# A change to a kernel

A Trainium2 kernel in raw Bass. Each change is traced through the code before it is run; then its result is given, and at the end why.

## The inputs

From the reference program:

~~~python
kernel_name = 'mk_dlrm_tower_d1_rec_r8_35d7d6'
~~~

The reference program's inputs, by name, type and shape:

~~~text
r_dense_t: float32 [512, 256]
ids: int32 [512, 26]
tbl_0: float32 [1000, 64]
tbl_1: float32 [1000, 64]
tbl_2: float32 [1000, 64]
tbl_3: float32 [1000, 64]
tbl_4: float32 [125000, 64]
tbl_5: float32 [1250, 64]
tbl_6: float32 [12500, 64]
tbl_7: float32 [12500, 64]
tbl_8: float32 [1250, 64]
tbl_9: float32 [1250, 64]
tbl_10: float32 [1000, 64]
tbl_11: float32 [125000, 64]
tbl_12: float32 [12500, 64]
tbl_13: float32 [1000, 64]
tbl_14: float32 [1250, 64]
tbl_15: float32 [1250, 64]
tbl_16: float32 [1250, 64]
tbl_17: float32 [125000, 64]
tbl_18: float32 [12500, 64]
tbl_19: float32 [1000, 64]
tbl_20: float32 [1250, 64]
tbl_21: float32 [1250, 64]
tbl_22: float32 [12500, 64]
tbl_23: float32 [1000, 64]
tbl_24: float32 [12500, 64]
tbl_25: float32 [12500, 64]
W_top1: float32 [768, 512]
b_top1: float32 [512]
W_top2: float32 [512, 256]
b_top2: float32 [256]
W_top3: float32 [256, 1]
L0_rec_Wd: float32 [128, 256]
L0_rec_gd: float32 [128]
L0_rec_bd: float32 [128]
L0_rec_Ws: float32 [128, 64]
L0_rec_gs: float32 [128]
L0_rec_bs: float32 [128]
L0_rec_Wsi: float32 [32, 26]
L0_rec_gsi: float32 [32]
L0_rec_bsi: float32 [32]
L0_rec_Wl: float32 [512, 528]
L0_rec_gl: float32 [512]
L0_rec_bl: float32 [512]
~~~

## The kernel

This version passes the check below. Parts that the changes do not touch are left out, as marked.

~~~python
from contextlib import ExitStack
import concourse.bass as bass
import numpy as np
from concourse import mybir
P = 128
BATCH, N_SPARSE, D_SPARSE, D_DENSE = 512, 26, 64, 256
E, PROJ, MAXD, DIMS_IN_USE = 128, 32, 512, 384
H1, H2 = 512, 256
EPS = 1e-5
QUARTERS = 4
QB = BATCH // QUARTERS
UNITS = 8
UB = QB // UNITS
TILES = QB * N_SPARSE // P
PERIOD = TILES // 2
BLOCK = 4
GROUPS = QB // BLOCK
BT = BLOCK * PROJ
BW = BT + BLOCK + 1
HALVES = 2
HB = UB // BLOCK // HALVES
KD = D_DENSE // P
KZ = DIMS_IN_USE // P
KTOP = KZ + KD
K1, K2 = H1 // P, H2 // P
XROWS = 2 * PROJ + 2
QT = P // PROJ
COLUMN_TILES = PROJ // QT
PAIR_TILES = COLUMN_TILES // 2
RELAY = 2
# ... lines 31 to 33 left out
def segments():
    out, col = [], 0
    for u in range(UNITS // 2):
        segs = []
        lo, hi = UB * u, UB * (u + 1)
        for t in range(PERIOD):
            first = max(lo, t * P // N_SPARSE)
# ... lines 41 to 46 left out
CHUNKS = chunk_pairs()
MIX, MIX_COLS = segments()
def pair_rows():
    out = []
    for kt in range(PAIR_TILES):
        for k in range(P):
            p, q = k % PROJ, QT * kt + k // PROJ
            upper = not q < p <= q + PROJ // 2
            out.append((p, q + PROJ // 2 * upper, upper))
    return out
def tower(nc, tables, ids, bases, eye, ws, wsi, owner, gs, bs, dense, wd, gd, bd, wl, wlx, upper, gpq, bpq, fold, foldx, xscale,
# ... lines 58 to 61 left out
    with ctx:
# ... lines 63 to 66 left out
        def sem(name):
            return ctx.enter_context(nc.semaphore(name))
        ids_sb = sb("ids_sb", [P, QUARTERS * TILES], i32)
        bases_sb = sb("bases_sb", [P, QUARTERS * TILES], i32)
        rows_sb = sb("rows_sb", [P, QUARTERS * TILES], i32)
        eye_sb = sb("eye_sb", [P, P])
# ... lines 73 to 93 left out
        tx = sb("tx", [E, 2, UB // BLOCK, BW])
        crossed = sb("crossed", [P, BW, GROUPS])
        pairsT = sb("pairsT", [P, COLUMN_TILES, QB])
        extraT = sb("extraT", [P, QB])
# ... lines 98 to 101 left out
        xstat = sb("xstat", [P, QUARTERS, 6])
        xmv = sb("xmv", [P, QUARTERS, 2])
        xstd = sb("xstd", [P, QUARTERS])
        xrstd = sb("xrstd", [P, QUARTERS])
        xn = sb("xn", [P, QUARTERS, E])
        xT = sb("xT", [E, QUARTERS, BLOCK, GROUPS])
# ... lines 108 to 111 left out
        wl_sb = sb("wl_sb", [P, PAIR_TILES, MAXD])
        wlx_sb = sb("wlx_sb", [PROJ, MAXD])
        wx = sb("wx", [XROWS, MAXD])
        upper_sb = sb("upper_sb", [P, PAIR_TILES], i32)
        gpq_sb = sb("gpq_sb", [P, 2, PAIR_TILES])
        bpq_sb = sb("bpq_sb", [P, 2, PAIR_TILES])
        gg = sb("gg", [P, PAIR_TILES])
        fold_sb = sb("fold_sb", [P, PAIR_TILES, XROWS])
        foldx_sb = sb("foldx_sb", [PROJ, XROWS])
        xscale_sb = sb("xscale_sb", [XROWS, 1])
        w1_sb = sb("w1_sb", [P, KTOP, H1])
        b1_sb = sb("b1_sb", [P, K1])
        w2_sb = sb("w2_sb", [P, K1, H2])
        b2_sb = sb("b2_sb", [P, K2])
        w3_sb = sb("w3_sb", [P, K2])
        gl_sb = sb("gl_sb", [P, KZ])
        bl_sb = sb("bl_sb", [P, KZ])
        wstat = sb("wstat", [P, 6])
        wmv = sb("wmv", [P, 2])
        wstd = sb("wstd", [P, 1])
        wrstd = sb("wrstd", [P, 1])
        zn = sb("zn", [P, DIMS_IN_USE])
        hz = sb("hz", [P, KZ, QB])
        h1 = sb("h1", [P, K1, QB])
        h2 = sb("h2", [P, K2, QB])
        y_all = sb("y_all", [1, QUARTERS, QB])
        pT = bank("pT")
        pY = [bank("pY0"), bank("pY1")]
        pA = [bank("pA0"), bank("pA1")]
        pZ = [bank("pZ0"), bank("pZ1")]
        pW = bank("pW")
# ... lines 143 to 148 left out
        wl_in = sem("wl_in")
# ... lines 150 to 169 left out
        wx_made = sem("wx_made")
        wl_ready = sem("wl_ready")
        gathered = [sem(f"gathered{u}") for u in range(UNITS)]
# ... lines 173 to 178 left out
        yn_ready = sem("yn_ready")
        mixed = sem("mixed")
        y2_ready = sem("y2_ready")
        squared2 = sem("squared2")
        summed2 = sem("summed2")
        std2_ready = sem("std2_ready")
        rstd2_ready = sem("rstd2_ready")
        x_placed = sem("x_placed")
        t_ready = sem("t_ready")
# ... lines 188 to 193 stand in the diff
        link_stats = sem("link_stats")
        link_mean = sem("link_mean")
        link_std = sem("link_std")
        link_rstd = sem("link_rstd")
        z_ready = sem("z_ready")
        z_transposed = sem("z_transposed")
        hz_ready = sem("hz_ready")
        top1_done = sem("top1_done")
# ... lines 202 to 207 stand in the diff
        def after(eng, semaphore, value):
            if not (isinstance(value, int) and value <= 0):
                eng.wait_ge(semaphore, value)
        def run_rounds(eng, step):
            for i in (0, 1):
                for s in range(UNITS):
                    step(i, s)
            with eng.Fori(2, QUARTERS) as i:
                for s in range(UNITS):
                    step(i, s)
            for s in range(LAG_Z):
                step(QUARTERS, s)
        def unit(i, s, lag):
            q, u = (i, s - lag) if s >= lag else (i - 1, s - lag + UNITS)
            if isinstance(i, int) and (q < 0 or q >= QUARTERS):
                return None
            return q, u
# ... lines 225 to 246 stand in the diff
            groups = slice(width * part, width * (part + 1))
            for b4 in samples:
                rows, at = slice(PROJ * b4, PROJ * (b4 + 1)), GROUPS * b4 + width * part
                for j in range(QT):
                    copy(pairsT[PROJ * j:PROJ * (j + 1), :, at:at + width],
                         crossed[rows, PROJ * b4 + j:PROJ * (b4 + 1):QT, groups])
                copy(extraT[0:PROJ, at:at + width], crossed[rows, BT + b4, groups])
                last = copy(extraT[PROJ:2 * PROJ, at:at + width], crossed[rows, BW - 1, groups])
            return last
        @block.gpsimd
        def _(pool):
            pool.wait_ge(rows_ready, 1)
            for q in range(QUARTERS):
                for u in range(UNITS):
                    lo, hi = 2 * CHUNKS[u][0], 2 * CHUNKS[u][1]
                    after(pool, transposed, UNITS * (q - 1) + u + 1)
                    for t in range(lo, hi):
                        c = q * TILES + t
                        nc.gpsimd.indirect_dma_start(
                            emb[:, t, :], None, tables[:, :],
                            bass.IndirectOffsetOnAxis(rows_sb[:, c:c + 1], 0)).then_inc(gathered[u], 16)
        @block.sync
        def _(sp):
            sp.dma_start(ids_sb[:, :], ids).then_inc(ids_in, 16)
            sp.dma_start(bases_sb[:, :], bases).then_inc(ids_in, 16)
            sp.dma_start(dense_sb[:, :, :], dense).then_inc(dense_in, 16)
            sp.dma_start(wd_sb[:, :, :], wd).then_inc(dense_in, 16)
            sp.dma_start(ws_sb[:, :, :], ws).then_inc(ws_in, 16)
            sp.dma_start(eye_sb[:, :], eye).then_inc(ws_in, 16)
            sp.dma_start(wsi_sb[:, :, :], wsi).then_inc(wsi_in, 16)
            sp.dma_start(owner_sb[:, :], owner).then_inc(wsi_in, 16)
            sp.dma_start(gs_sb[:, :], gs).then_inc(gsbs_in, 16)
# ... lines 279 to 297 stand in the diff
            sp.dma_start(bl_sb[:, :], bl).then_inc(top_in, 16)
            for k in range(KTOP):
                sp.dma_start(w1_sb[:, k, :], w1[:, k, :]).then_inc(top_in, 16)
                if k == 2:
                    sp.wait_ge(gathered[4], 16 * 4)
            sp.wait_ge(gathered[5], 16 * 2)
            sp.dma_start(w2_sb[:, :, :], w2).then_inc(top_in, 16)
            sp.dma_start(b2_sb[:, :], b2).then_inc(top_in, 16)
            sp.dma_start(w3_sb[:, :], w3).then_inc(top_in, 16)
            sp.wait_ge(pW_free, QUARTERS + 1)
            sp.dma_start(out, y_all[:, :, :]).then_inc(y_out, 16)
            sp.wait_ge(y_out, 16)
        @block.tensor
        def _(pe):
            def keep_warm(products):
                for _ in range(products):
                    nc.tensor.matmul(pT[:, :], zeros[:, 0:P], zeros[:, :], start=True, stop=True)
            def project_x():
                pe.wait_ge(dense_in, 32)
                for t in range(QUARTERS):
                    for k in range(KD):
                        mm = nc.tensor.matmul(pW[:, E * t:E * (t + 1)], dense_sb[:, k, P * t:P * (t + 1)],
                                              wd_sb[:, k, :], start=k == 0, stop=k == KD - 1)
                mm.then_inc(x_projected, 1)
            def prepare_shift():
                pe.wait_ge(wsi_steps, 3)
                pe.wait_ge(gsbs_in, 32)
                nc.tensor.matmul(pZ[0][:, 0:PROJ], bs_rep[:, :], wsi_sb[0:N_SPARSE, 0, :],
                                 start=True, stop=True).then_inc(shift_made, 1)
            def transpose_x():
                pe.wait_ge(x_normed, 1)
                for t in range(QUARTERS):
                    mm = nc.tensor.transpose(pZ[1][:, P * t:P * (t + 1)], xn[:, t, :], eye_sb[:, :])
                mm.then_inc(x_transposed, 1)
            def sum_x():
                pe.wait_ge(shift_ready, 1)
# ... lines 334 to 345 stand in the diff
                pe.wait_ge(gathered[u], 32 * (hi - lo) * (q + 1))
                after(pe, embT_ready, n)
                for j in range(lo, hi):
                    mm = nc.tensor.transpose(pT[:, P * (j - lo):P * (j - lo + 1)],
                                             emb[:, 2 * j:2 * j + 2, :].rearrange("p t d -> p (t d)"), eye_sb[:, :])
                mm.then_inc(transposed, 1)
            def stage_y(q, u):
                n = UNITS * q + u
                lo, hi = CHUNKS[u]
                pe.wait_ge(embT_ready, n + 1)
                after(pe, yn_ready, n - 1)
                for j in range(hi - lo):
                    mm = nc.tensor.matmul(pY[u % 2][:, 2 * E * j:2 * E * (j + 1)], embT[:, u % 2, P * j:P * (j + 1)],
                                          ws_sb[:, :, :].rearrange("p t e -> p (t e)"), start=True, stop=True)
                mm.then_inc(projected, 1)
            def stage_a(q, u):
                n = UNITS * q + u
                pe.wait_ge(yn_ready, n + 1)
                if isinstance(q, int) and q == 0 and u < len(MIX):
                    pe.wait_ge(mix_ready, u + 1)
                after(pe, y2_ready, n - 1)
                segs = MIX[u % len(MIX)]
                for t, first, count, col in segs:
                    tile = PERIOD * (u // len(MIX)) + t
                    mm = nc.tensor.matmul(
                        pA[u % 2][:, PROJ * first:PROJ * (first + count)], yn[:, tile, :],
                        mix_sb[:, col // PROJ:col // PROJ + count, :].rearrange("p b c -> p (b c)"),
                        start=t == segs[0][0], stop=t == segs[-1][0], skip_group_check=True)
                mm.then_inc(mixed, 1)
            def stage_z(q, u):
                n = UNITS * q + u
                pe.wait_ge(t_ready, n + 1)
                pe.wait_ge(x_placed, n + 1)
                if isinstance(q, int) and n == 0:
                    pe.wait_ge(sx_ready, 1)
                for h in range(HALVES):
                    after(pe, cross_copied, HALVES * (n - 1) + h + 1)
                    for j in range(HB):
                        block_tx = tx[:, u % 2, HB * h + j]
                        mm = nc.tensor.matmul(pZ[h][:, BW * j:BW * (j + 1)], block_tx[:, 0:BT],
# ... lines 386 to 407 stand in the diff
                pe.wait_ge(top_in, TOP_LOADS)
                for c in range(lo, hi):
                    for k in range(KTOP):
                        rhs = hz[:, k, :] if k < KZ else dense_sb[:, k - KZ, bass.ts(q, QB)]
                        mm = nc.tensor.matmul(pW[:, QB * c:QB * (c + 1)], w1_sb[:, k, P * c:P * (c + 1)], rhs,
                                              start=k == 0, stop=k == KTOP - 1)
                if hi == K1:
                    mm.then_inc(top1_done, 1)
            def top2(q):
                pe.wait_ge(h1_ready, q + 1)
                for c in range(K2):
                    for k in range(K1):
                        mm = nc.tensor.matmul(pW[:, QB * c:QB * (c + 1)], w2_sb[:, k, P * c:P * (c + 1)], h1[:, k, :],
                                              start=k == 0, stop=k == K1 - 1)
                mm.then_inc(top2_done, 1)
            def top3(q):
                pe.wait_ge(h2_ready, q + 1)
                for k in range(K2):
                    mm = nc.tensor.matmul(pW[0:1, 0:QB], w3_sb[:, k:k + 1], h2[:, k, :],
                                          start=k == 0, stop=k == K2 - 1)
                mm.then_inc(top3_done, 1)
            def step(i, s):
                first = isinstance(i, int) and i == 0
                if (at := unit(i, s, LAG_Z)):
                    stage_z(*at)
                if not first and (at := unit(i, s, 0)):
# ... lines 434 to 436 left out
                if (at := quarter(i, s, TRANSPOSE)):
                    transpose_z(*at)
                for when, lo, hi in LINKS:
                    if (at := quarter(i, s, when)):
                        link(*at, lo, hi)
                for when, lo, hi in TOP1:
                    if (at := quarter(i, s, when)):
                        top1(*at, lo, hi)
                if (at := quarter(i, s, TOP2)):
                    top2(*at)
                if (at := quarter(i, s, TOP3)):
                    top3(*at)
                if first and s == 0:
                    prepare_shift()
                if first and s == 2:
                    transpose_x()
                if first and s == 3:
# ... lines 454 to 488 stand in the diff
            pe.wait_ge(zeros_ready, 1)
            keep_warm(WARM_START)
            project_x()
            pe.wait_ge(ws_in, 32)
            pe.wait_ge(ws_steps, 3)
            run_rounds(pe, step)
            finish()
        @block.scalar
        def _(act):
            def root_x():
                act.wait_ge(x_stats, 2 * QUARTERS)
                act.activation(xstd[:, :], xmv[:, :, 1], ACT.Sqrt, bias=eps[:, :]).then_inc(x_std, 1)
            def make_sx():
                act.wait_ge(sx_made, 1)
                act.activation(sx[:, :], pZ[0][0:1, :], ACT.Copy).then_inc(sx_ready, 1)
            def scale_wl(k):
                act.wait_ge(gg_ready, 1)
                act.wait_ge(wx_made, 1)
                act.activation(wl_sb[:, k, :], wl_sb[:, k, :], ACT.Copy, scale=gg[:, k:k + 1]).then_inc(wl_ready, 1)
            def copy_embT(q, u):
                n = UNITS * q + u
                w = P * (CHUNKS[u][1] - CHUNKS[u][0])
                act.wait_ge(transposed, n + 1)
                after(act, projected, n - 1)
                act.activation(embT[:, u % 2, 0:w], pT[:, 0:w], ACT.Copy).then_inc(embT_ready, 1)
            def square1(q, u):
                n = UNITS * q + u
                w = 2 * (CHUNKS[u][1] - CHUNKS[u][0])
                act.wait_ge(projected, n + 1)
                after(act, std1_ready, n - 1)
# ... lines 519 to 521 left out
            def root1(q, u):
                n = UNITS * q + u
                w = 2 * (CHUNKS[u][1] - CHUNKS[u][0])
                act.wait_ge(summed1, n + 1)
                after(act, rstd1_ready, n - 1)
                act.activation(std1[:, u % 2, 0:w], ss1[:, u % 2, 0:w], ACT.Sqrt, bias=eps[:, :],
                               scale=1.0 / E).then_inc(std1_ready, 1)
            def square2(q, u):
                n = UNITS * q + u
                act.wait_ge(y2_ready, n + 1)
                after(act, summed2, n - 1)
                act.activation(sq2[:, u % 2], y2[:, u % 2], ACT.Square).then_inc(squared2, 1)
            def root2(q, u):
                n = UNITS * q + u
                act.wait_ge(summed2, n + 1)
                after(act, rstd2_ready, n - 1)
                act.activation(std2[:, u % 2], ss2[:, u % 2], ACT.Sqrt, bias=eps[:, :],
                               scale=1.0 / PROJ).then_inc(std2_ready, 1)
            def copy_cross(q, u):
                n = UNITS * q + u
                for h in range(HALVES):
# ... lines 543 to 548 stand in the diff
                                   ACT.Copy).then_inc(cross_copied, 1)
            def root_link(q):
                act.wait_ge(link_mean, q + 1)
                act.activation(wstd[:, :], wmv[:, 1:2], ACT.Sqrt, bias=eps[:, :]).then_inc(link_std, 1)
            def copy_hz(q):
                act.wait_ge(z_transposed, q + 1)
                act.wait_ge(top_in, TOP_LOADS)
                for k in range(KZ):
                    a = act.activation(hz[:, k, :], pW[:, QB * k:QB * (k + 1)], ACT.Identity, bias=bl_sb[:, k:k + 1],
                                       scale=gl_sb[:, k:k + 1])
                a.then_inc(hz_ready, 1)
            def relu1(q):
                act.wait_ge(top1_done, q + 1)
                for c in range(K1):
                    a = act.activation(h1[:, c, :], pW[:, QB * c:QB * (c + 1)], ACT.Relu, bias=b1_sb[:, c:c + 1])
                a.then_inc(h1_ready, 1)
            def relu2(q):
                act.wait_ge(top2_done, q + 1)
                for c in range(K2):
                    a = act.activation(h2[:, c, :], pW[:, QB * c:QB * (c + 1)], ACT.Relu, bias=b2_sb[:, c:c + 1])
                a.then_inc(h2_ready, 1)
            def step(i, s):
                first = isinstance(i, int) and i == 0
                if (at := unit(i, s, LAG_Y)):
                    copy_embT(*at)
                if first and s == 1:
                    root_x()
                if (at := unit(i, s, LAG_Y2)):
                    square2(*at)
                if (at := unit(i, s, LAG_Z)):
                    copy_cross(*at)
                if (at := unit(i, s, LAG_Y)):
                    square1(*at)
                    root1(*at)
                if first and s == 4:
# ... lines 584 to 589 stand in the diff
                    copy_hz(*at)
                if (at := quarter(i, s, TOP1[-1][0])):
                    relu1(*at)
                if (at := quarter(i, s, TOP2)):
# ... lines 594 to 610 stand in the diff
            act.wait_ge(consts_ready, 1)
            act.activation(std2[:, 0, 0:1], eps[:, :], ACT.Sqrt)
            run_rounds(act, step)
            finish()
        @block.vector
        def _(dve):
            V = nc.vector
            def prepare():
                V.memset(zeros[:, :], 0.0).then_inc(zeros_ready, 1)
                V.memset(ones[:, :], 1.0)
                V.memset(tx[:, :, :, BW - 1:BW], 1.0)
                V.memset(extraT[2 * PROJ:3 * PROJ, :], 1.0).then_inc(relaid, 1)
                V.memset(eps[:, :], EPS).then_inc(consts_ready, 1)
                dve.wait_ge(ids_in, 32)
                V.tensor_tensor(rows_sb[:, :], ids_sb[:, :], bases_sb[:, :], ALU.add).then_inc(rows_ready, 1)
                dve.wait_ge(ws_in, 32)
                V.tensor_reduce(ws_mean[:, :], ws_sb[:, :, :], AX.X, ALU.add).then_inc(ws_steps, 1)
                dve.wait_ge(ws_steps, 1)
                V.tensor_scalar(ws_mean[:, :], ws_mean[:, :], 1.0 / E, None, ALU.mult).then_inc(ws_steps, 1)
                dve.wait_ge(ws_steps, 2)
                V.tensor_tensor(ws_sb[:, :, :], ws_sb[:, :, :], ws_mean[:, :, None].broadcast_to([P, 2, E]),
                                ALU.subtract).then_inc(ws_steps, 1)
            def centre_wsi():
                dve.wait_ge(wsi_in, 32)
                V.tensor_reduce(wsi_mean[:, :], wsi_sb[:, :, :], AX.X, ALU.add).then_inc(wsi_steps, 1)
                dve.wait_ge(wsi_steps, 1)
                V.tensor_scalar(wsi_mean[:, :], wsi_mean[:, :], 1.0 / PROJ, None, ALU.mult).then_inc(wsi_steps, 1)
                dve.wait_ge(wsi_steps, 2)
                V.tensor_tensor(wsi_sb[:, :, :], wsi_sb[:, :, :],
                                wsi_mean[:, :, None].broadcast_to([P, PERIOD, PROJ]), ALU.subtract).then_inc(wsi_steps, 1)
            def spread_mix(u):
                dve.wait_ge(wsi_steps, 3)
                for t, first, count, col in MIX[u]:
                    blocks = slice(col // PROJ, col // PROJ + count)
                    v = V.tensor_tensor(mix_sb[:, blocks, :], wsi_sb[:, t:t + 1, :].broadcast_to([P, count, PROJ]),
                                        owner_sb[:, blocks, None].broadcast_to([P, count, PROJ]), ALU.mult)
                v.then_inc(mix_ready, 1)
            def stats_x():
                dve.wait_ge(x_projected, 1)
                for t in range(QUARTERS):
                    V.bn_stats(xstat[:, t, :], pW[:, E * t:E * (t + 1)]).then_inc(x_stats, 1)
                dve.wait_ge(x_stats, QUARTERS)
                for t in range(QUARTERS):
                    V.bn_aggr(xmv[:, t, :], xstat[:, t, :]).then_inc(x_stats, 1)
            def norm_x():
                dve.wait_ge(x_std, 1)
                V.reciprocal(xrstd[:, :], xstd[:, :]).then_inc(x_rstd, 1)
                dve.wait_ge(x_rstd, 1)
                for t in range(QUARTERS):
                    v = V.tensor_scalar(xn[:, t, :], pW[:, E * t:E * (t + 1)], xmv[:, t, 0:1], xrstd[:, t:t + 1],
                                        ALU.subtract, ALU.mult)
                v.then_inc(x_normed, 1)
            def affine_x():
                dve.wait_ge(gdbd_in, 32)
                dve.wait_ge(x_transposed, 1)
                V.tensor_scalar(xT[:, :, :, :].rearrange("e q b g -> e (q b g)"), pZ[1][:, :], gd_sb[:, :],
                                bd_sb[:, :], ALU.mult, ALU.add).then_inc(x_ready, 1)
            def make_shift():
                dve.wait_ge(shift_made, 1)
                dve.wait_ge(gsbs_in, 32)
                V.tensor_copy(shift[:, :], pZ[0][:, 0:PROJ]).then_inc(shift_ready, 1)
            def fold_link():
                dve.wait_ge(wl_in, 16 * (PAIR_TILES + 7))
                V.tensor_tensor(gg[:, :], gpq_sb[:, 0, :], gpq_sb[:, 1, :], ALU.mult).then_inc(gg_ready, 1)
                V.scalar_tensor_tensor(fold_sb[:, :, XROWS - 1], bpq_sb[:, 0, :], float(E), bpq_sb[:, 1, :],
                                       ALU.mult, ALU.mult).then_inc(fold_ready, 1)
            def scale_link():
                dve.wait_ge(wx_made, 1)
                V.tensor_scalar(wx[:, :], pW[0:XROWS, :], xscale_sb[:, :], None, ALU.mult).then_inc(pW_free, 1)
            def invert1(q, u):
                n = UNITS * q + u
                w = 2 * (CHUNKS[u][1] - CHUNKS[u][0])
                dve.wait_ge(std1_ready, n + 1)
                after(dve, yn_ready, n - 1)
                V.reciprocal(rstd1[:, u % 2, 0:w], std1[:, u % 2, 0:w]).then_inc(rstd1_ready, 1)
            def norm1(q, u):
                n = UNITS * q + u
                lo, hi = 2 * CHUNKS[u][0], 2 * CHUNKS[u][1]
                w = hi - lo
                dve.wait_ge(rstd1_ready, n + 1)
                after(dve, mixed, n - UNITS + 2)
                V.tensor_tensor(yn[:, lo:hi, :], pY[u % 2][:, 0:w * E].rearrange("p (t e) -> p t e", e=E),
                                rstd1[:, u % 2, 0:w, None].broadcast_to([P, w, E]), ALU.mult).then_inc(yn_ready, 1)
            def affine2(q, u):
                n = UNITS * q + u
                dve.wait_ge(mixed, n + 1)
                after(dve, squared2, n - 1)
                after(dve, t_ready, n - 1)
                V.scalar_tensor_tensor(y2[:, u % 2], pA[u % 2][:, :].rearrange("e (b c) -> e b c", c=PROJ),
                                       gs_sb[:, :], shift[:, None, :].broadcast_to([E, UB, PROJ]),
                                       ALU.mult, ALU.add).then_inc(y2_ready, 1)
            def sum2(q, u):
                n = UNITS * q + u
                dve.wait_ge(squared2, n + 1)
                after(dve, std2_ready, n - 1)
                V.tensor_reduce(ss2[:, u % 2], sq2[:, u % 2], AX.X, ALU.add).then_inc(summed2, 1)
            def invert2(q, u):
                n = UNITS * q + u
                dve.wait_ge(std2_ready, n + 1)
                after(dve, t_ready, n - 1)
                V.reciprocal(rstd2[:, u % 2], std2[:, u % 2]).then_inc(rstd2_ready, 1)
            def place_x(q, u):
                n = UNITS * q + u
                after(dve, cross_done, HALVES * (n - 1))
                g = (UB // BLOCK) * u
                V.tensor_copy(tx[:, u % 2, :, BT:BT + BLOCK],
                              xT[:, q, :, g:g + UB // BLOCK].rearrange("e b g -> e g b")
                              if isinstance(q, int) else
                              xT[:, bass.ds(q, 1), :, g:g + UB // BLOCK].rearrange("e o b g -> e (o g) b")
                              ).then_inc(x_placed, 1)
            def norm2(q, u):
                n = UNITS * q + u
                dve.wait_ge(rstd2_ready, n + 1)
                V.tensor_tensor(tx[:, u % 2, :, 0:BT].rearrange("e g (b c) -> e g b c", b=BLOCK),
                                y2[:, u % 2].rearrange("e (g b) c -> e g b c", b=BLOCK),
                                rstd2[:, u % 2].rearrange("e (g b) -> e g b", b=BLOCK)[:, :, :, None]
                                .broadcast_to([E, UB // BLOCK, BLOCK, PROJ]), ALU.mult).then_inc(t_ready, 1)
# ... lines 728 to 737 stand in the diff
                V.copy_predicated(pairsT[:, 0:PAIR_TILES, :],
                                  upper_sb[:, :, None].broadcast_to([P, PAIR_TILES, QB]),
# ... lines 740 to 753 stand in the diff
                y_q = y_all[:, q, :] if isinstance(q, int) else y_all[:, bass.ds(q, 1), :].rearrange("o q b -> o (q b)")
                V.tensor_scalar(y_q, pW[0:1, 0:QB], 1.0, None, ALU.mult).then_inc(pW_free, 1)
            def step(i, s):
                first = isinstance(i, int) and i == 0
                if first and s == 0:
                    stats_x()
# ... lines 760 to 769 stand in the diff
                    affine2(*at)
# ... lines 771 to 776 stand in the diff
                    norm2(*at)
                if (at := unit(i, s, LAG_Y2)):
                    sum2(*at)
                if first and s < len(MIX) - 1:
                    spread_mix(s + 1)
                for when, part, samples in RELAYS:
                    if (at := quarter(i, s, when)):
                        relay_on_dve(*at, part, samples)
                if (at := quarter(i, s, OVERLAY)):
                    overlay(*at)
                if (at := quarter(i, s, LINKED)):
                    link_norm(*at)
                if (at := quarter(i, s, TOP3)):
                    copy_y(*at)
            prepare()
# ... lines 792 to 801 stand in the diff
    from concourse.bass_utils import run_bass_kernel_spmd
    a = {name: np.asarray(value) for name, value in inputs.items()}
    tables = [a[f"tbl_{n}"] for n in range(N_SPARSE)]
    f32 = a["W_top1"].dtype
    starts = np.cumsum([0] + [t.shape[0] for t in tables[:-1]]).astype(np.int32)
    bases = np.tile(starts, BATCH).reshape(QUARTERS * TILES, P).T
    ids = a["ids"].reshape(QUARTERS * TILES, P).T
    ws = np.zeros((P, 2, E), f32)
# ... lines 810 to 812 left out
    for u, segs in enumerate(MIX):
        for t, first, count, col in segs:
            for b in range(count):
                sample = (t * P + np.arange(P)) // N_SPARSE
                owner[:, col // PROJ + b] = sample == UB * u + first + b
    dense = a["r_dense_t"].reshape(QUARTERS, GROUPS, BLOCK, KD, P).transpose(4, 3, 0, 2, 1).reshape(P, KD, BATCH)
    wd = a["L0_rec_Wd"].T.reshape(KD, P, E).transpose(1, 0, 2)
    wl = np.zeros((PAIR_TILES * P, MAXD), f32)
    gpq = np.zeros((2, PAIR_TILES * P), f32)
    bpq = np.zeros((2, PAIR_TILES * P), f32)
    fold = np.zeros((PAIR_TILES * P, XROWS), f32)
    g, b = a["L0_rec_gsi"], a["L0_rec_bsi"]
    for r, (p, q, upper) in enumerate(pair_rows()):
        if not (upper and p == q - PROJ // 2):
            hi, lo = max(p, q), min(p, q)
            wl[r] = a["L0_rec_Wl"][:, (hi + 1) * hi // 2 + lo + 1]
            gpq[:, r] = g[p], g[q]
            bpq[:, r] = b[p], b[q]
            fold[r, PROJ + p], fold[r, PROJ + q] = b[q], b[p]
    upper = np.array([u for _, _, u in pair_rows()], np.int32).reshape(PAIR_TILES, P).T
    wlx = a["L0_rec_Wl"][:, [(p + 1) * p // 2 for p in range(PROJ)]].T
    foldx = np.zeros((PROJ, XROWS), f32)
# ... lines 835 to 839 left out
    arrays = {
        "tables": np.concatenate(tables), "ids": ids, "bases": bases, "eye": np.eye(P, dtype=f32), "ws": ws,
        "wsi": wsi, "owner": owner, "gs": a["L0_rec_gs"][:, None], "bs": a["L0_rec_bs"][None, :], "dense": dense, "wd": wd,
        "gd": a["L0_rec_gd"][:, None], "bd": a["L0_rec_bd"][:, None], "wl": k_tiles(wl), "wlx": wlx, "upper": upper,
        "gpq": gpq.reshape(2, PAIR_TILES, P).transpose(2, 0, 1), "bpq": bpq.reshape(2, PAIR_TILES, P).transpose(2, 0, 1),
        "fold": k_tiles(fold), "foldx": foldx, "xscale": xscale,
        "w1": k_tiles(np.concatenate([a["W_top1"][:DIMS_IN_USE], a["W_top1"][MAXD:]])),
        "b1": k_tiles(a["b_top1"]), "w2": k_tiles(a["W_top2"]), "b2": k_tiles(a["b_top2"]),
        "w3": k_tiles(a["W_top3"])[:, :, 0],
        "gl": k_tiles(a["L0_rec_gl"][:DIMS_IN_USE]), "bl": k_tiles(a["L0_rec_bl"][:DIMS_IN_USE]),
# ... lines 850 to 853 left out
    out = nc.dram_tensor("out_y", (1, QUARTERS, QB), mybir.dt.float32, kind="ExternalOutput").ap()
# ... lines 855 to 857 left out
    return y.reshape(QUARTERS, BLOCK, GROUPS).transpose(0, 2, 1).reshape(BATCH, 1)
~~~

## The check

Each version is built for the chip and then run in the instruction-level simulator with its race detector on. The run must end, and the outputs must be finite and agree with the reference within bounds. A version can fail by a data race, a semaphore race, a deadlock, NaN or inf, wrong values, a read of memory that it has not written, or a refusal by the build. The simulator fills memory that was never written with NaN and refuses most reads of bytes that still belong to an earlier tile.

## Change 1, to the kernel above

~~~diff
--- before.py
+++ after.py
@@ -188,6 +188,7 @@
         cross_done = sem("cross_done")
         cross_copied = sem("cross_copied")
         relaid = sem("relaid")
+        relaid_act = sem("relaid_act")
         extra_ready = sem("extra_ready")
         overlaid = sem("overlaid")
         linked = sem("linked")
@@ -202,6 +203,9 @@
         h1_ready = sem("h1_ready")
         top2_done = sem("top2_done")
         h2_ready = sem("h2_ready")
+        hz_by_dve = sem("hz_by_dve")
+        h1_by_dve = sem("h1_by_dve")
+        h2_by_dve = sem("h2_by_dve")
         top3_done = sem("top3_done")
         pW_free = sem("pW_free")
         y_out = sem("y_out")
@@ -225,22 +229,29 @@
         def quarter(i, s, when):
             if s != when[1] or isinstance(i, int) and not 0 <= i - when[0] < QUARTERS:
                 return None
+            if isinstance(i, int) and i == QUARTERS and when > TRANSPOSE:
+                return None
             return (i - when[0],)
         TOP_LOADS = 16 * (KTOP + 6)
         LAG_Y, LAG_YN, LAG_A, LAG_Y2, LAG_T, LAG_Z = 1, 2, 2, 3, 4, 5
         RELAYS = [((1, 1), 0, (0,)), ((1, 2), 0, (1,)), ((1, 3), 0, (2,)), ((1, 4), 0, (3,)),
-                  ((1, 5), 1, (0, 1)), ((1, 6), 1, (2, 3))]
+                  ((1, 5), 1, (0, 1)), ((1, 6), 1, (2,))]
+        ACT_RELAY = (1, 6), 1, (3,)
         OVERLAY = (1, 6)
         LINKS = [((1, 7), 0, PAIR_TILES // 2), ((2, 0), PAIR_TILES // 2, PAIR_TILES)]
         LINKED = LINKS[-1][0]
         TRANSPOSE = (2, 1)
-        TOP1 = [((2, 2), 0, K1 // 2), ((2, 3), K1 // 2, K1)]
-        TOP2 = (2, 4)
-        TOP3 = (2, 5)
-        WARM_START, WARM_RELAY, WARM_NORM = 5, 3, 1
+        TOP1 = [((2, 2), 0, 1), ((2, 3), 1, 3), ((2, 4), 3, K1)]
+        TOP2 = (2, 5)
+        TOP3 = (2, 6)
+        WARM_START = 4
         LAST = QUARTERS - 1
-        ACT_SAMPLES = (3,)
         TOP1_BANKS, TOP2_BANKS = [*pY, *pA], pZ
+        HZ_ON_ACT = 1
+        def is_last(q):
+            return isinstance(q, int) and q == LAST
+        def link_bank(q):
+            return pT if is_last(q) else pW
         block = ctx.enter_context(nc.Block())
         def relay(copy, part, samples):
             width = GROUPS // RELAY
@@ -279,19 +290,19 @@
             sp.dma_start(bs_rep[:, :], bs.broadcast_to([N_SPARSE, E])).then_inc(gsbs_in, 16)
             sp.dma_start(gd_sb[:, :], gd).then_inc(gdbd_in, 16)
             sp.dma_start(bd_sb[:, :], bd).then_inc(gdbd_in, 16)
-            sp.wait_ge(gathered[0], 16 * 4)
-            sp.dma_start(wl_sb[:, 0, :], wl[:, 0, :]).then_inc(wl_in, 16)
-            sp.dma_start(wl_sb[:, 1, :], wl[:, 1, :]).then_inc(wl_in, 16)
-            sp.dma_start(fold_sb[:, :, :], fold).then_inc(wl_in, 16)
-            sp.wait_ge(gathered[1], 16 * 4)
-            sp.dma_start(wl_sb[:, 2, :], wl[:, 2, :]).then_inc(wl_in, 16)
-            sp.dma_start(wl_sb[:, 3, :], wl[:, 3, :]).then_inc(wl_in, 16)
-            sp.dma_start(wlx_sb[:, :], wlx).then_inc(wl_in, 16)
-            sp.dma_start(upper_sb[:, :], upper).then_inc(wl_in, 16)
             sp.dma_start(gpq_sb[:, :, :], gpq).then_inc(wl_in, 16)
             sp.dma_start(bpq_sb[:, :, :], bpq).then_inc(wl_in, 16)
             sp.dma_start(foldx_sb[:, :], foldx).then_inc(wl_in, 16)
             sp.dma_start(xscale_sb[:, :], xscale).then_inc(wl_in, 16)
+            sp.wait_ge(gathered[0], 16 * 4)
+            sp.dma_start(fold_sb[:, :, :], fold).then_inc(wl_in, 16)
+            sp.dma_start(wl_sb[:, 0, :], wl[:, 0, :]).then_inc(wl_in, 16)
+            sp.dma_start(wl_sb[:, 1, :], wl[:, 1, :]).then_inc(wl_in, 16)
+            sp.dma_start(wl_sb[:, 2, :], wl[:, 2, :]).then_inc(wl_in, 16)
+            sp.wait_ge(gathered[1], 16 * 4)
+            sp.dma_start(wl_sb[:, 3, :], wl[:, 3, :]).then_inc(wl_in, 16)
+            sp.dma_start(wlx_sb[:, :], wlx).then_inc(wl_in, 16)
+            sp.dma_start(upper_sb[:, :], upper).then_inc(wl_in, 16)
             sp.wait_ge(gathered[3], 16 * 4)
             sp.dma_start(b1_sb[:, :], b1).then_inc(top_in, 16)
             sp.dma_start(gl_sb[:, :], gl).then_inc(top_in, 16)
@@ -334,12 +345,13 @@
                 pe.wait_ge(x_ready, 1)
                 nc.tensor.matmul(pZ[0][0:1, :], ones[:, :], xT[:, :, :, :].rearrange("e q b g -> e (q b g)"),
                                  start=True, stop=True).then_inc(sx_made, 1)
-            def prepare_link():
+            def prepare_link(lo, hi):
                 pe.wait_ge(fold_ready, 1)
-                for k in range(PAIR_TILES):
+                for k in range(lo, hi):
                     nc.tensor.matmul(pW[0:XROWS, :], fold_sb[:, k, :], wl_sb[:, k, :], start=k == 0, stop=False)
-                nc.tensor.matmul(pW[0:XROWS, :], foldx_sb[:, :], wlx_sb[:, :],
-                                 start=False, stop=True).then_inc(wx_made, 1)
+                if hi == PAIR_TILES:
+                    nc.tensor.matmul(pW[0:XROWS, :], foldx_sb[:, :], wlx_sb[:, :],
+                                     start=False, stop=True).then_inc(wx_made, 1)
             def stage_t(q, u):
                 n = UNITS * q + u
                 lo, hi = CHUNKS[u]
@@ -386,22 +398,24 @@
                                               block_tx, start=True, stop=True)
                     mm.then_inc(cross_done, 1)
             def link(q, lo, hi):
+                pL = link_bank(q)
                 if lo == 0:
-                    pe.wait_ge(pW_free, q + 1)
+                    if not is_last(q):
+                        pe.wait_ge(pW_free, q + 1)
                     pe.wait_ge(extra_ready, q + 1)
-                    nc.tensor.matmul(pW[:, :], extraT[0:XROWS, :], wx[:, :], start=True, stop=False)
+                    nc.tensor.matmul(pL[:, :], extraT[0:XROWS, :], wx[:, :], start=True, stop=False)
                     if isinstance(q, int) and q == 0:
                         pe.wait_ge(wl_ready, PAIR_TILES)
                     pe.wait_ge(overlaid, q + 1)
                 for k in range(lo, hi):
-                    mm = nc.tensor.matmul(pW[:, :], pairsT[:, k, :], wl_sb[:, k, :], start=False,
+                    mm = nc.tensor.matmul(pL[:, :], pairsT[:, k, :], wl_sb[:, k, :], start=False,
                                           stop=k == PAIR_TILES - 1)
                 if hi == PAIR_TILES:
                     mm.then_inc(linked, 1)
             def transpose_z(q):
                 pe.wait_ge(z_ready, q + 1)
                 for k in range(KZ):
-                    mm = nc.tensor.transpose(pW[:, P * k:P * (k + 1)], zn[:, P * k:P * (k + 1)], eye_sb[:, :])
+                    mm = nc.tensor.transpose(link_bank(q)[:, P * k:P * (k + 1)], zn[:, P * k:P * (k + 1)], eye_sb[:, :])
                 mm.then_inc(z_transposed, 1)
             def top1(q, lo, hi):
                 pe.wait_ge(hz_ready, q + 1)
@@ -454,35 +468,48 @@
                     sum_x()
                 if (at := unit(i, s, LAG_A)):
                     stage_a(*at)
+                if first and s == 3:
+                    prepare_link(0, PAIR_TILES // 2)
                 if first and s == 4:
-                    prepare_link()
+                    prepare_link(PAIR_TILES // 2, PAIR_TILES)
                 if first:
                     stage_t(i, s)
             def finish():
-                top3(LAST - 1)
-                keep_warm(WARM_RELAY)
+                top1(LAST - 1, 0, K1)
                 link(LAST, 0, PAIR_TILES)
                 for c in range(K1):
                     for k in range(KZ, KTOP):
                         nc.tensor.matmul(TOP1_BANKS[c][:, 0:QB], w1_sb[:, k, P * c:P * (c + 1)],
                                          dense_sb[:, k - KZ, QB * LAST:QB * (LAST + 1)], start=k == KZ, stop=False)
-                keep_warm(WARM_NORM)
                 transpose_z(LAST)
-                pe.wait_ge(hz_ready, LAST + 1)
-                for c in range(K1):
-                    for k in range(KZ):
+                top2(LAST - 1)
+                for k in range(KZ):
+                    if k < HZ_ON_ACT:
+                        pe.wait_ge(hz_ready, LAST + k + 1)
+                    else:
+                        pe.wait_ge(hz_by_dve, k - HZ_ON_ACT + 1)
+                    for c in range(K1):
                         mm = nc.tensor.matmul(TOP1_BANKS[c][:, 0:QB], w1_sb[:, k, P * c:P * (c + 1)], hz[:, k, :],
                                               start=False, stop=k == KZ - 1)
-                    mm.then_inc(top1_done, 1)
+                        if k == KZ - 1:
+                            mm.then_inc(top1_done, 1)
+                top3(LAST - 1)
                 for k in range(K1):
-                    pe.wait_ge(h1_ready, LAST + k + 1)
+                    if k % 2 == 0:
+                        pe.wait_ge(h1_ready, LAST + k // 2 + 1)
+                    else:
+                        pe.wait_ge(h1_by_dve, k // 2 + 1)
                     for c in range(K2):
                         mm = nc.tensor.matmul(TOP2_BANKS[c][:, 0:QB], w2_sb[:, k, P * c:P * (c + 1)], h1[:, k, :],
                                               start=k == 0, stop=k == K1 - 1)
                         if k == K1 - 1:
                             mm.then_inc(top2_done, 1)
+                pe.wait_ge(pW_free, LAST + 1)
                 for k in range(K2):
-                    pe.wait_ge(h2_ready, LAST + k + 1)
+                    if k % 2 == 0:
+                        pe.wait_ge(h2_ready, LAST + k // 2 + 1)
+                    else:
+                        pe.wait_ge(h2_by_dve, k // 2 + 1)
                     mm = nc.tensor.matmul(pW[0:1, 0:QB], w3_sb[:, k:k + 1], h2[:, k, :],
                                           start=k == 0, stop=k == K2 - 1)
                 mm.then_inc(top3_done, 1)
@@ -543,6 +570,8 @@
                     act.wait_ge(cross_done, HALVES * n + h + 1)
                     if u % (UNITS // RELAY) == 0 and h == 0:
                         after(act, relaid, RELAY * (q - 1) + u // (UNITS // RELAY) + 2)
+                        if u > 0:
+                            after(act, relaid_act, q)
                     g = (UB // BLOCK) * u + HB * h
                     act.activation(crossed[:, :, g:g + HB].rearrange("p c g -> p g c"),
                                    pZ[h][:, 0:HB * BW].rearrange("p (g c) -> p g c", c=BW),
@@ -584,6 +613,8 @@
                     make_sx()
                 if isinstance(i, int) and i == 1 and s < PAIR_TILES:
                     scale_wl(s)
+                if (at := quarter(i, s, ACT_RELAY[0])):
+                    relay_on_act(*at, *ACT_RELAY[1:])
                 if (at := quarter(i, s, LINKED)):
                     root_link(*at)
                 if (at := quarter(i, s, TRANSPOSE)):
@@ -594,17 +625,23 @@
                     relu2(*at)
                 if (at := unit(i, s, LAG_Y2)):
                     root2(*at)
+            def relay_on_act(q, part, samples):
+                act.wait_ge(cross_copied, HALVES * (UNITS * q + UNITS // RELAY * (part + 1)))
+                relay(lambda to, of: act.activation(to, of, ACT.Copy), part, samples).then_inc(relaid_act, 1)
             def finish():
-                act.wait_ge(linked, LAST)
-                act.wait_ge(cross_copied, HALVES * UNITS * QUARTERS)
-                relay(lambda out, in_: act.activation(out, in_, ACT.Copy), RELAY - 1, ACT_SAMPLES).then_inc(relaid, 1)
+                relay_on_act(LAST, *ACT_RELAY[1:])
+                relu1(LAST - 1)
                 root_link(LAST)
-                copy_hz(LAST)
-                for c in range(K1):
+                act.wait_ge(z_transposed, LAST + 1)
+                for k in range(HZ_ON_ACT):
+                    act.activation(hz[:, k, :], pT[:, QB * k:QB * (k + 1)], ACT.Identity, bias=bl_sb[:, k:k + 1],
+                                   scale=gl_sb[:, k:k + 1]).then_inc(hz_ready, 1)
+                relu2(LAST - 1)
+                for c in range(0, K1, 2):
                     act.wait_ge(top1_done, LAST + c + 1)
                     act.activation(h1[:, c, :], TOP1_BANKS[c][:, 0:QB], ACT.Relu,
                                    bias=b1_sb[:, c:c + 1]).then_inc(h1_ready, 1)
-                for c in range(K2):
+                for c in range(0, K2, 2):
                     act.wait_ge(top2_done, LAST + c + 1)
                     act.activation(h2[:, c, :], TOP2_BANKS[c][:, 0:QB], ACT.Relu,
                                    bias=b2_sb[:, c:c + 1]).then_inc(h2_ready, 1)
@@ -728,10 +765,11 @@
             def relay_on_dve(q, part, samples):
                 dve.wait_ge(cross_copied, HALVES * (UNITS * q + UNITS // RELAY * (part + 1)))
                 v = relay(V.tensor_copy, part, samples)
-                if samples[-1] == BLOCK - 1 or q is LAST and samples[-1] == ACT_SAMPLES[0] - 1 and part == RELAY - 1:
+                if samples[-1] == (BLOCK if part == 0 else ACT_RELAY[2][0]) - 1:
                     v.then_inc(relaid, 1)
             def overlay(q):
-                dve.wait_ge(relaid, RELAY * (q + 1) + 1 + (q is LAST))
+                dve.wait_ge(relaid_act, q + 1)
+                dve.wait_ge(relaid, RELAY * (q + 1) + 1)
                 V.tensor_copy(extraT[2 * PROJ:2 * PROJ + 1, :],
                               sx[0:1, QB * q:QB * (q + 1)] if isinstance(q, int) else
                               sx[0:1, bass.ts(q, QB)]).then_inc(extra_ready, 1)
@@ -740,14 +778,14 @@
                                   pairsT[:, PAIR_TILES:COLUMN_TILES, :]).then_inc(overlaid, 1)
             def link_norm(q):
                 dve.wait_ge(linked, q + 1)
-                V.bn_stats(wstat[:, :], pW[:, :]).then_inc(link_stats, 1)
+                V.bn_stats(wstat[:, :], link_bank(q)[:, :]).then_inc(link_stats, 1)
                 dve.wait_ge(consts_ready, 1)
                 dve.wait_ge(link_stats, q + 1)
                 V.bn_aggr(wmv[:, :], wstat[:, :]).then_inc(link_mean, 1)
                 dve.wait_ge(link_std, q + 1)
                 V.reciprocal(wrstd[:, :], wstd[:, :]).then_inc(link_rstd, 1)
                 dve.wait_ge(link_rstd, q + 1)
-                V.tensor_scalar(zn[:, :], pW[:, 0:DIMS_IN_USE], wmv[:, 0:1], wrstd[:, :],
+                V.tensor_scalar(zn[:, :], link_bank(q)[:, 0:DIMS_IN_USE], wmv[:, 0:1], wrstd[:, :],
                                 ALU.subtract, ALU.mult).then_inc(z_ready, 1)
             def copy_y(q):
                 dve.wait_ge(top3_done, q + 1)
@@ -760,10 +798,6 @@
                     make_shift()
                 if first and s == 1:
                     norm_x()
-                if first and s == 2:
-                    affine_x()
-                if first and s == 4:
-                    fold_link()
                 if first and s == 5:
                     scale_link()
                 if (at := unit(i, s, LAG_Y2)):
@@ -771,6 +805,9 @@
                 if (at := unit(i, s, LAG_YN)):
                     invert1(*at)
                     norm1(*at)
+                if first and s == 2:
+                    affine_x()
+                    fold_link()
                 if (at := unit(i, s, LAG_T)):
                     invert2(*at)
                     place_x(*at)
@@ -792,10 +829,23 @@
             centre_wsi()
             spread_mix(0)
             run_rounds(dve, step)
-            relay_on_dve(LAST, RELAY - 1, tuple(range(ACT_SAMPLES[0])))
-            copy_y(LAST - 1)
+            for _, part, samples in RELAYS[-2:]:
+                relay_on_dve(LAST, part, samples)
             overlay(LAST)
             link_norm(LAST)
+            dve.wait_ge(z_transposed, LAST + 1)
+            for k in range(HZ_ON_ACT, KZ):
+                V.tensor_scalar(hz[:, k, :], pT[:, QB * k:QB * (k + 1)], gl_sb[:, k:k + 1], bl_sb[:, k:k + 1],
+                                ALU.mult, ALU.add).then_inc(hz_by_dve, 1)
+            for c in range(1, K1, 2):
+                dve.wait_ge(top1_done, LAST + c + 1)
+                V.tensor_scalar(h1[:, c, :], TOP1_BANKS[c][:, 0:QB], b1_sb[:, c:c + 1], 0.0,
+                                ALU.add, ALU.max).then_inc(h1_by_dve, 1)
+            copy_y(LAST - 1)
+            for c in range(1, K2, 2):
+                dve.wait_ge(top2_done, LAST + c + 1)
+                V.tensor_scalar(h2[:, c, :], TOP2_BANKS[c][:, 0:QB], b2_sb[:, c:c + 1], 0.0,
+                                ALU.add, ALU.max).then_inc(h2_by_dve, 1)
             copy_y(LAST)
 def kernel(**inputs):
     import concourse.bacc as bacc
~~~

### Trace

1. Hunks in order.
- New semaphores `relaid_act`, `hz_by_dve`, `h1_by_dve`, `h2_by_dve`.
- `quarter` drops steps later than `TRANSPOSE` in round 4; RELAYS' last entry loses sample 3 to `ACT_RELAY`; TOP1 in three parts, TOP2 (2,5), TOP3 (2,6); `link_bank` gives `pT` for q = 3.
- SP: the `wl_in` loads are reordered.
- `prepare_link` split over s = 3 and 4.
- `link`, `transpose_z` use `link_bank`; no `pW_free` wait for q = 3.
- PE `finish` reordered, `keep_warm` calls removed, new waits.
- `copy_cross` waits on `relaid_act`.
- ACT: `relay_on_act` in `step`; `finish` does part of `hz`, `h1`, `h2`.
- DVE: `relaid` condition, `overlay` waits, `link_norm` bank, `fold_link` moved to s = 2, tail writes the rest of `hz`, `h1`, `h2`.

2. Constants: PAIR_TILES = 4, KZ = 3, K1 = 4, K2 = 2, QB = 128, LAST = 3. Round 4 runs s = 0..4 only.

3. `wl_in`: the hunk has gpq, bpq, foldx, xscale, fold, four wl, wlx, upper = 11 DMAs, 176. `fold_link` waits `16 * (PAIR_TILES + 7)` = 176, the full count. Can the earlier wait at DVE round 0, s = 2 hang? SP needs only `gathered[0]` and `gathered[1]` at 64; Pool's q = 0 gathers have `after(pool, transposed, UNITS * (q - 1) + u + 1)` with value ≤ 0. No cycle.

4. `prepare_link(0, 2)` at s = 3 writes `pW[0:XROWS]` with start at k = 0. Is `pW` free of `norm_x`? PE's `transpose_x` at s = 2 waited `x_normed` 1. No other `pW` matmul stands between s = 3 and s = 4 of round 0. `scale_wl` waits `wx_made`, raised by the last matmul. Closed.

5. `relaid`: part 0 increments at sample 3, part 1 at sample 2: two per quarter plus the memset's 1. `overlay(q)` waits 2(q+1)+1: q = 0 gives 3, q = 3 gives 9. The tail: round 4 s = 1..4 hold (1,1)..(1,4), all below (2,1), so kept; `RELAYS[-2:]` adds part 1, total 1 + 8 = 9. Met. `relaid_act`: rounds 1, 2, 3 at s = 6 give 1, 2, 3, `finish` gives 4; `overlay` waits q+1.

6. `copy_cross(q, 4)` runs at round q+1, s = 1 and overwrites part 1 of `crossed`; it waits `relaid_act` ≥ q, raised at round q, s = 6 on the same engine. `relay_on_act(q)` waits `cross_copied` 16(q+1), raised by ACT at round q+1, s = 4. Both reachable.

7. `relay_on_act` overwrites `pairsT` and `extraT` columns for sample 3; is `link(q-1)` finished? In the loop, ACT ran `root_link(q-1)` at s = 0 of the same round, behind `link_mean`, behind `linked`. In `finish` the removed `act.wait_ge(linked, LAST)` is covered the same way: (2,0) survives in round 4, `root_link(2)` waited `link_mean` 3. `overlay(q-1)`'s access to `pairsT` precedes `link` through `overlaid`. Closed.

8. Shifted top stages in the loop. TOP1 parts write columns 128c of `pW`, each group closing within its call; `relu1` at (2,4) waits `top1_done`, raised only at hi = 4. `top2` waits `h1_ready`, `top3` waits `h2_ready`, `copy_y` at s = 6 raises `pW_free`, `link` at s = 7 waits for it. Round 4 keeps `link(2, 2, 4)` and `transpose_z(2)`, and drops the rest for q = 2, which `finish` does.

9. PE `finish`. `top1(2, 0, 4)` waits `hz_ready` 3 from `copy_hz(2)`. `link(3)` writes `pT`: the last reader is `copy_embT(3, 7)`, and `stage_y(3, 7)` waited `embT_ready` 32. `hz` is overwritten after `z_transposed` 4, whose transposes follow `top1(2)`; the Trainium skill, TensorE: Matmul & The Clock Gate, states that matmuls end in program order. `transpose_z(3)` waits `z_ready` 4, after `link_norm`'s reads of `pT`. `top2(2)` waits `h1_ready` 3 from `relu1(2)`. No cycle: ACT's order relay, `relu1(2)`, `root_link(3)`, hz, `relu2(2)` matches PE's.

10. Do two engines meet in `pT`? `transpose_z(3)` writes `pT[:, 0:384]` and raises `z_transposed` to 4. ACT: `act.wait_ge(z_transposed, LAST + 1)`, then reads `pT[:, 0:128]` for k = 0. DVE: `dve.wait_ge(z_transposed, LAST + 1)`, then reads `pT[:, 128:256]` and `pT[:, 256:384]`. `pT` is one `bank("pT")`; `link` writes it whole with MAXD = 512 columns, 2 KiB per partition, and all 128 partitions are read by both. Before its wait DVE waits only on `linked`, `link_stats`, `link_std`, `link_rstd`; `link_std` comes from `root_link`, which precedes ACT's read. No DVE wait on `hz_ready`, no ACT wait on `hz_by_dve`. Both start on the same increment. The Trainium skill, PSUM — Partial Sum Buffer, states that two engines on one bank and quadrant collide, a ScalarE read with a VectorE read included, even on disjoint columns. This is an unordered bank access, on every schedule.

11. Counts after that point. `top1_done`: q = 0, 1, 2 give 3, then k = 2 gives 4..7 for c = 0..3; waits LAST + c + 1 = 4..7. ACT reads `pY0`, `pA0`; DVE reads `pY1`, `pA1`; each after its bank's last matmul, separate banks. `h1_ready` 4, 5 and `h1_by_dve` 1, 2 match PE's waits. `top2_done` 4, 5: ACT reads `pZ0`, DVE `pZ1`.

12. `h1` overwrite against `top2(2)`'s read: `top1_done` 4 is raised by matmuls after `top2(2)`. `h2` overwrite against `top3(2)`: `top2_done` 4 follows it on PE. `top3(2)` waits `h2_ready` 3, after `relu2(2)`'s reads of `pW`. `pW_free`: `scale_link` 1, `copy_y` 0, 1, 2 make 4; `pe.wait_ge(pW_free, LAST + 1)` = 4 guards the final matmul. SP waits 5. Is `pW` free for `top1(2)`? `copy_hz(2)` read it before `hz_ready` 3. All hold.

13. Operands: the new `tensor_scalar` calls take one PSUM tensor input, SBUF fp32 pointer scalars and SBUF outputs; `top_in` was passed by PE at `top1` before `z_transposed` 4 and `top1_done`, so `gl_sb`, `bl_sb`, `b1_sb`, `b2_sb` have landed. Legal.

14. Weighing. Counts, slots and waits close everywhere except step 10: ACT and DVE read bank `pT` with nothing between them, released by one increment of `z_transposed`. No earlier fault was found. The forecast is a PSUM bank conflict reported as a data race in the tail.

Verdict before the run: it fails with a data race (chance of passing: 14 in 100).

### Result

The version failed with a data race.

~~~text
PsumBankConflict: PSUM bank conflict (core 0): Activation READ(pT) and the earlier DVE READ(pT) both use PSUM bank 0, partitions 0-31, and nothing orders them: the earlier instruction is DVE instruction #466 and engine Activation is only synchronized with DVE instructions through #464.
Prior Instruction I-2777 : DVE TensorScalarPtr out=[dt.float32@hz_set+256:[[384, 128], [1, 128]]] in=[dt.float32@pT_set+256:[[512, 128], [1, 128]], dt.float32@gl_sb_set+2:[[3, 128], [1, 1]], dt.float32@bl_sb_set+2:[[3, 128], [1, 1]]] op0=AluOpType.mult reverse0=False op1=AluOpType.add reverse1=False apply_transpose=False is_tensor_scalar_addr=False is_scalar_tensor_tensor=False is_tensor_tensor_scan=False negate_second_output=False  update:S[hz_by_dve]++1
Current Instruction I-1915 : ACT Activation wait:S[z_transposed]>=4 out=[dt.float32@hz_set:[[384, 128], [1, 128]]] in=[dt.float32@pT_set:[[512, 128], [1, 128]], dt.float32@bl_sb_set:[[3, 128], [1, 1]], dt.float32@gl_sb_set:[[3, 128], [1, 1]], 0] func=ActivationFunctionType.Identity  update:S[hz_ready]++1
~~~

## Trying a fix

Step 10 found it: both reads follow `z_transposed` 4. DVE #466 is the k = 2 read at `pT_set+256`, Activation's is k = 0, and #464 is `link_norm`'s last instruction. A repair needs separate banks; moving tile 0 to `pZ[0]` keeps the split parallel, whereas a wait would serialise it.

~~~diff
--- before.py
+++ after.py
@@ -416,5 +416,6 @@
                 pe.wait_ge(z_ready, q + 1)
                 for k in range(KZ):
-                    mm = nc.tensor.transpose(link_bank(q)[:, P * k:P * (k + 1)], zn[:, P * k:P * (k + 1)], eye_sb[:, :])
+                    pL = pZ[0] if is_last(q) and k < HZ_ON_ACT else link_bank(q)
+                    mm = nc.tensor.transpose(pL[:, P * k:P * (k + 1)], zn[:, P * k:P * (k + 1)], eye_sb[:, :])
                 mm.then_inc(z_transposed, 1)
             def top1(q, lo, hi):
@@ -635,5 +636,5 @@
                 act.wait_ge(z_transposed, LAST + 1)
                 for k in range(HZ_ON_ACT):
-                    act.activation(hz[:, k, :], pT[:, QB * k:QB * (k + 1)], ACT.Identity, bias=bl_sb[:, k:k + 1],
+                    act.activation(hz[:, k, :], pZ[0][:, QB * k:QB * (k + 1)], ACT.Identity, bias=bl_sb[:, k:k + 1],
                                    scale=gl_sb[:, k:k + 1]).then_inc(hz_ready, 1)
                 relu2(LAST - 1)
~~~

ACT now reads only `pZ[0]` and DVE only `pT`. The transpose into `pZ[0]` follows the last `copy_cross` through `relaid_act`, `overlay` and `extra_ready`. The final `TOP2_BANKS` matmul overwrites it after PE's wait for `hz_ready` 4. No count or allocation changes. The later `h1` and `h2` reads already use separate banks. The remaining risk is a second tail fault that the conflict hid, or a left-out line. Chance of passing: 88 in 100.

The patched version passed the check.

The run confirms the cure within the simulator; the patched version was not run on a chip. It adds no wait and keeps both `hz` shares unordered against each other. "A repair needs separate banks" is too strong: `dve.wait_ge(hz_ready, LAST + 1)` would also order the reads. "ACT now reads only `pZ[0]` and DVE only `pT`" holds for the last `hz` reads alone: `relu2(LAST - 1)` then reads `pW`.

## Why change 1 failed

The deciding rule is in the Trainium skill, PSUM — Partial Sum Buffer: two engines on one bank and quadrant collide, read against read and disjoint columns included. In the passing kernel `copy_hz` read all three slices on ACT alone, so no second engine read the transposes. A chip would be harmed too: by that page an overlap raises `PSUM_COLLISION` and colliding readers mostly get wrong data (not run on a chip).

The trace in hindsight. Step 10 decided it before the run. Its list of the waits before DVE's read is not complete: `link_norm` also waits on `consts_ready`, which DVE raises itself, and before it the tail waits on `relaid`, which DVE raises itself too, and on `cross_copied` and `relaid_act`, whose increments from ACT all precede ACT's read of `pT`. None of these orders the two reads, so the conclusion stands. Step 10 rested on the left-out definition of `bank`; the message's row of 512 fp32 in bank 0 agrees with it. Step 4 rested partly on left-out lines of PE's `step`. The trace named no second fault, and the patched version, which changes only the bank of the last quarter's tile 0, passes the simulator with the counts of steps 5, 11 and 12 unchanged.

To carry over. When the evacuation of a PSUM result is split between ScalarE and VectorE, check that the two reads use different banks or different quadrants of one bank, or that one is ordered after the other; disjoint columns and read-only access do not make a shared bank and quadrant safe.
